# A change to a kernel

A Trainium2 kernel in raw Bass. Each change is traced through the code before it is run; then its result is given, and at the end why.

## The inputs

From the reference program:

~~~python
kernel_name = 'mk_decoder_preln_d2_seqx_r8_70d41b'
~~~

The reference program's inputs, by name, type and shape:

~~~text
x: float32 [64, 128, 128]
ctx_1024: float32 [64, 77, 128]
mask_BxS2_ik0: int32 [64, 77]
L0_attn_w_qkv: float32 [384, 128]
L0_attn_b_qkv: float32 [384]
L0_attn_w_out: float32 [128, 128]
L0_attn_b_out: float32 [128]
L0_xattn_ln_g: float32 [128]
L0_xattn_ln_b: float32 [128]
L0_xattn_Wq: float32 [128, 1024]
L0_xattn_Wkv: float32 [128, 2048]
L0_xattn_Wm: float32 [128, 1024]
L0_xattn_Wo: float32 [1024, 128]
L0_xattn_bo: float32 [128]
L0_ffn_router_w: float32 [8, 128]
L0_ffn_w1: float32 [8, 128, 512]
L0_ffn_b1: float32 [8, 512]
L0_ffn_w2: float32 [8, 512, 128]
L0_ffn_b2: float32 [8, 128]
L1_attn_W1: float32 [128, 512]
L1_attn_b1: float32 [512]
L1_attn_W2: float32 [128, 128]
L1_attn_b2: float32 [128]
L1_attn_gamma: float32 [128]
L1_attn_beta: float32 [128]
L1_xattn_Wq: float32 [128, 128]
L1_xattn_bq: float32 [128]
L1_xattn_Wk: float32 [128, 128]
L1_xattn_bk: float32 [128]
L1_xattn_Wv: float32 [128, 128]
L1_xattn_bv: float32 [128]
L1_xattn_Wo: float32 [128, 128]
L1_xattn_bo: float32 [128]
L1_ffn_w_gate: float32 [352, 128]
L1_ffn_w_up: float32 [352, 128]
L1_ffn_w_down: float32 [128, 352]
~~~

## The kernel

This version passes the check below. Parts that the changes do not touch are left out, as marked.

~~~python
from contextlib import ExitStack
import numpy as np
import concourse.bass as bass
from concourse import mybir
F32 = mybir.dt.float32
BF16 = mybir.dt.bfloat16
I32 = mybir.dt.int32
U32 = mybir.dt.uint32
ALU = mybir.AluOpType
ACT = mybir.ActivationFunctionType
AX = mybir.AxisListType
B, S, D = 64, 128, 128
# ... lines 13 to 17 left out
E, FF = 8, 512
CAP = -(-3 * B * S // (2 * E))
# ... lines 20 to 23 left out
def due(value):
    return not isinstance(value, int) or value > 0
def inside(b):
    return not isinstance(b, int) or 0 <= b < B
class Memory:
# ... lines 29 to 36 left out
    def sbuf(self, name, shape, dt=F32):
        return self.ctx.enter_context(self.nc.sbuf_tensor(f"{self.stage}_{name}", list(shape), dt))
    def psum(self, name, shape, dt=F32):
        return self.ctx.enter_context(self.nc.psum_tensor(f"{self.stage}_{name}", list(shape), dt))
    def sem(self, name):
        self.sems.append(self.nc.alloc_semaphore(f"{self.stage}_{name}"))
        return self.sems[-1]
def over_sequences(eng, step, n=B, head=2, tail=2):
    for b in range(head):
        step(b, b % 2, False)
    with eng.Fori(head // 2, (n - tail) // 2) as j:
        for r in range(2):
            step(2 * j + r, r, False)
    for b in range(n - tail, n):
        step(b, b % 2, b == n - 1)
def load_all(nc, pairs, mem):
    sem = mem.sem("loaded")
# ... lines 54 to 62 left out
    def __init__(self, mem, name="ln"):
        self.stats = mem.sbuf(f"{name}_stats", [128, 2, 6])
        self.mv = mem.sbuf(f"{name}_mean_var", [128, 2, 2])
        self.var_eps = mem.sbuf(f"{name}_var_eps", [128, 2])
        self.rstd = mem.sbuf(f"{name}_rstd", [128, 2])
        self.xn = mem.sbuf(f"{name}_xn", [128, 2, D])
        self.stats_done = mem.sem(f"{name}_stats_done")
        self.moments_done = mem.sem(f"{name}_moments_done")
        self.eps_added = mem.sem(f"{name}_eps_added")
        self.rstd_done = mem.sem(f"{name}_rstd_done")
        self.xn_done = mem.sem(f"{name}_xn_done")
def norm_statistics(dve, ln, x, b, p):
    if due(b - 1):
        dve.wait_ge(ln.xn_done, b - 1)
    dve.bn_stats(ln.stats[:, p], x).then_inc(ln.stats_done, 1)
    dve.wait_ge(ln.stats_done, b + 1)
def norm_moments(dve, ln, p):
    dve.bn_aggr(ln.mv[:, p], ln.stats[:, p]).then_inc(ln.moments_done, 1)
def norm_rsqrt(pool, ln, consts, b, p):
    pool.wait_ge(ln.moments_done, b + 1)
    pool.tensor_tensor(ln.var_eps[:, p:p + 1], ln.mv[:, p, 1:2], consts.eps[:, 0:1], ALU.add)\
        .then_inc(ln.eps_added, 1)
    pool.wait_ge(ln.eps_added, b + 1)
    pool.tensor_tensor(ln.rstd[:, p:p + 1], ln.var_eps[:, p:p + 1], consts.minus_half[:, 0:1], ALU.pow)\
        .then_inc(ln.rstd_done, 1)
def norm_apply(dve, ln, x, b, p):
    dve.wait_ge(ln.rstd_done, b + 1)
    dve.tensor_scalar(ln.xn[:, p], x, ln.mv[:, p, 0:1], ln.rstd[:, p:p + 1], ALU.subtract, ALU.mult)\
        .then_inc(ln.xn_done, 1)
def stage_causal_attention(nc, X, w, consts):
    with ExitStack() as ctx:
        mem = Memory(nc, ctx, "a")
# ... lines 95 to 106 left out
        xT = mem.sbuf("xT", [128, 128])
# ... lines 108 to 122 left out
        pm = mem.psum("pm", [128, 512])
        p_xT, p_v, p_y = pf[:, 0:128], pm[:, 0:128], pm[:, 128:256]
        ready = mem.sem("ready")
        xT_made, xT_copied = mem.sem("xT_made"), mem.sem("xT_copied")
# ... lines 127 to 134 left out
        y_made, y_added, bo_added = mem.sem("y_made"), mem.sem("y_added"), mem.sem("bo_added")
        ln = NormBuffers(mem, "ln")
        with nc.Block() as block:
            @block.tensor
            def _(pe):
                def transpose_x(b, p):
                    pe.wait_ge(ln.xn_done, b + 1)
                    if due(4 * b):
                        pe.wait_ge(turned, 4 * b)
                    pe.transpose(p_xT, ln.xn[:, p], consts.ident[:]).then_inc(xT_made, 1)
# ... lines 145 to 164 left out
                def transposes(b, p, u):
                    n = 4 * b + u
                    if u % 2:
                        pe.wait_ge(pn_odd, 2 * b + u // 2 + 1)
                    else:
                        pe.wait_ge(pn_even, 2 * b + u // 2 + 1)
                    if due(n - 1):
                        pe.wait_ge(prT_made, n - 1)
                    for g in range(NG):
                        last = pe.transpose(tr[:, u % 2, 128 * g:128 * g + 128], pn[:, u % 2, g], consts.ident[:])
                    last.then_inc(tr_made, 1)
# ... lines 176 to 186 left out
                def project_out(b):
                    pe.wait_ge(oT_made, b + 1)
                    pe.wait_ge(vx_made, b + 3 if not isinstance(b, int) else min(b + 3, B))
                    pe.matmul(p_y, oT[:], woT[:], start=True, stop=True).then_inc(y_made, 1)
                def step(b, p, last):
                    first = isinstance(b, int) and b == 0
                    ahead = not isinstance(b, int) or b + 2 < B
# ... lines 194 to 224 left out
            def _(dve):
                def rotate(b, p):
# ... lines 227 to 229 left out
                    for n in range(4):
                        dve.scalar_tensor_tensor(out=turn[:, n], in0=pf[:, 128 * n:128 * n + 128],
                                                 scalar=bias[:, n:n + 1], in1=rope[:, n], op0=ALU.add,
                                                 op1=ALU.mult).then_inc(turned, 1)
# ... lines 234 to 239 left out
                    dve.tensor_tensor(qk[:, p], t[:, :, 0], t[:, :, 1], ALU.add).then_inc(roped, 1)
                def spread_values(b, p):
                    dve.wait_ge(v_made, b + 1)
                    if due(4 * b - 4):
                        dve.wait_ge(pv_made, 4 * b - 4)
                    out = vx[:, p].rearrange("p u (g v d) -> p u v g d", v=NU, d=DH)
                    for u in range(NU):
                        pick = lambda t: t.rearrange("p (g u d) -> p u g d", u=NU, d=DH)[:, u]
                        op = dve.tensor_tensor(out[:, u, u], pick(p_v), pick(bv[:]), ALU.add)
                    op.then_inc(vx_made, 1)
                def lowest(b, u):
                    n = 4 * b + u
                    if due(n - 1):
                        dve.wait_ge(exped, n - 1)
                    dve.wait_ge(scored, n + 1)
                    dve.tensor_reduce(low[:, u % 2], sc[:, u % 2].rearrange("p (g k) -> p g k", g=NG),
                                      AX.X, ALU.min).then_inc(low_found, 1)
# ... lines 257 to 265 left out
                def divide_odd(b, u):
# ... lines 267 to 270 left out
                    dve.tensor_tensor(pn[:, 1, :, 0:128], pr[:, 1],
                                      rec[:, 1].unsqueeze(2).broadcast_to([128, NG, 128]), ALU.mult)\
                        .then_inc(pn_odd, 1)
                def copy_out(b):
                    if due(b):
                        dve.wait_ge(y_made, b)
                    dve.wait_ge(pv_made, 4 * b + 4)
                    dve.tensor_copy(oT[:], po[:, 0:128]).then_inc(oT_made, 1)
                def residual(b):
                    dve.wait_ge(bo_added, b + 1)
# ... lines 281 to 298 stand in the diff
                    divide_odd(b, 3)
                    if inside(b + 1):
                        lowest(b + 1, 1)
                    if inside(b - 1):
                        residual(b - 1)
                    if inside(b + 2):
# ... lines 305 to 310 stand in the diff
                        norm_apply(dve, ln, X[:, b + 3], b + 3, 1 - p)
                    if last:
                        copy_out(b)
                        residual(b)
# ... lines 315 to 317 left out
                for b in (0, 1, 2):
                    norm_statistics(dve, ln, X[:, b], b, b % 2)
                    norm_moments(dve, ln, b % 2)
                    if due(b - 1):
                        dve.wait_ge(xT_made, b - 1)
# ... lines 323 to 332 left out
            def _(act):
                def copy_xT(b):
# ... lines 335 to 338 left out
                    act.wait_ge(xT_made, b + 1)
                    act.activation(xT[:], p_xT, ACT.Copy).then_inc(xT_copied, 1)
# ... lines 341 to 353 left out
                def copy_probs(b, u):
# ... lines 355 to 357 left out
                    act.activation(prT[:, u % 2], tr[:, u % 2].rearrange("p (g k) -> p g k", g=NG),
                                   ACT.Copy).then_inc(prT_made, 1)
                def step(b, p, last):
                    for u in range(NU):
                        if u < 2:
                            exponentials(b, u + 2)
                        elif inside(b + 1):
                            exponentials(b + 1, u - 2)
                        copy_probs(b, u)
                        if u == 1 and inside(b + 2):
                            copy_xT(b + 2)
# ... lines 369 to 374 left out
            def _(pool):
                def spread_keys(b, p, u):
# ... lines 377 to 379 left out
                    pool.tensor_tensor(kx[:, p, u], qk[:, p, 1].unsqueeze(1).broadcast_to([128, NG, 128]),
                                       hsel[:, NG * u:NG * u + NG].unsqueeze(2).broadcast_to([128, NG, 128]),
                                       ALU.mult).then_inc(kx_made, 1)
# ... lines 383 to 390 left out
                def add_bias(b):
                    pool.wait_ge(ln.xn_done, b + 1)
                    pool.tensor_tensor(X[:, b], X[:, b], bo[:], ALU.add).then_inc(bo_added, 1)
# ... lines 394 to 414 left out
def stage_memory_attention(nc, X, w, consts):
    NP = XH // 2
    KN = S + CK
    with ExitStack() as ctx:
        mem = Memory(nc, ctx, "b")
# ... lines 420 to 434 left out
        xT = mem.sbuf("xT", [128, 128])
# ... lines 436 to 450 left out
        pm = mem.psum("pm", [128, 512])
# ... lines 452 to 454 left out
        xT_made, xT_copied = mem.sem("xT_made"), mem.sem("xT_copied")
# ... lines 456 to 461 left out
        y_made, y_added, x_written = mem.sem("y_made"), mem.sem("y_added"), mem.sem("x_written")
        ln = NormBuffers(mem, "ln")
# ... lines 464 to 468 left out
        with nc.Block() as block:
# ... lines 470 to 475 left out
                def step(b, p, last):
                    load(b, p)
# ... lines 478 to 480 left out
                def transpose_x(b, p):
                    pe.wait_ge(ln2.xn_done, b + 1)
                    if due(b - 2):
                        pe.wait_ge(y_added, b - 2)
                    pe.transpose(p_xT, ln2.xn[:, p], consts.ident[:]).then_inc(xT_made, 1)
# ... lines 486 to 519 left out
                def transposes(b, i):
                    n = NP * b + i
                    pe.wait_ge(normed, 2 * n + 2)
                    if due(NP // 2 * b + i // 2):
                        pe.wait_ge(prT_odd if i % 2 else prT_even, NP // 2 * b + i // 2)
                    for h in range(2):
                        for t in range(2):
                            o = 256 * h + 128 * t
                            last = pe.transpose(tr[:, i % 2, o:o + 128], pn[:, i % 2, h, 128 * t:128 * t + 128],
                                                consts.ident[:])
                    last.then_inc(tr_made, 1)
# ... lines 531 to 582 left out
            def _(dve):
                def lowest(b, i):
                    n = NP * b + i
                    if due(n - 1):
                        dve.wait_ge(exped, n - 1)
                    dve.wait_ge(scored, n + 1)
                    dve.tensor_reduce(low[:, i % 2], sc[:, i % 2, 0:2 * KN].rearrange("p (h k) -> p h k", h=2),
                                      AX.X, ALU.min).then_inc(low_found, 1)
# ... lines 591 to 614 left out
                def step(b, p, last):
                    ahead = not isinstance(b, int) or b + 2 < B
# ... lines 617 to 665 left out
            def _(act):
                def copy_xT(b):
                    if due(NC_ * b):
                        act.wait_ge(pj_made, NC_ * b)
                    act.wait_ge(xT_made, b + 1)
                    act.activation(xT[:], p_xT, ACT.Identity, bias=gain[:, 1:2], scale=gain[:, 0:1])\
                        .then_inc(xT_copied, 1)
# ... lines 673 to 712 left out
                def copy_out(b, half):
                    if half == 0:
                        if due(b):
                            act.wait_ge(y_made, b)
                    act.wait_ge(pv_made, NP * b + 4 * half + 4)
                    act.activation(oT[:, 4 * half:4 * half + 4], po[:].rearrange("p (i q) -> p i q", i=4),
                                   ACT.Copy).then_inc(oT_made, 1)
# ... lines 720 to 745 left out
            def _(pool):
                def step(b, p, last):
                    if not isinstance(b, int) or b + 2 < B:
                        norm_rsqrt(pool, ln, consts, b + 2, p)
                        norm_rsqrt(pool, ln2, consts, b + 2, p)
                for b in (0, 1):
                    norm_rsqrt(pool, ln, consts, b, b)
                    norm_rsqrt(pool, ln2, consts, b, b)
                over_sequences(pool, step)
def stage_route(nc, X, w, consts, routed):
    XN, gate, put_slot, get_slot, buf = routed
    EB = E * B
    with ExitStack() as ctx:
        mem = Memory(nc, ctx, "r")
        rwT = mem.sbuf("rwT", [128, E])
        tri = mem.sbuf("tri", [128, 128])
        rank = mem.sbuf("rank", [128, E])
# ... lines 763 to 769 stand in the diff
        top = mem.sbuf("top", [128, B])
        total = mem.sbuf("total", [128, B])
        hit = mem.sbuf("hit", [128, B, E])
        one_hot = mem.sbuf("one_hot", [128, B, E])
        counts = [mem.sbuf("counts0", [128, B + 1, E]), mem.sbuf("counts1", [128, B + 1, E])]
        place = mem.sbuf("place", [128, B, E])
        pos = mem.sbuf("pos", [128, B])
        start = mem.sbuf("start", [128, B])
# ... lines 778 to 784 stand in the diff
        logits_made, logits_copied = mem.sem("logits_made"), mem.sem("logits_copied")
        zeroed, buf_zeroed = mem.sem("zeroed"), mem.sem("buf_zeroed")
# ... lines 787 to 793 stand in the diff
            def _(sp):
                sp.wait_ge(zeroed, 1)
                for n in range(rows.shape[0]):
# ... lines 797 to 816 stand in the diff
                pe.matmul(p_all[:, 0:EB], ones[:], flat, start=True, stop=True)
# ... lines 818 to 861 stand in the diff
                    op.then_inc(routing, 1)
# ... lines 863 to 869 stand in the diff
                chain(dve.tensor_reduce(total[:], hit[:], AX.X, ALU.add))
                chain(dve.tensor_reduce(top[:], hit[:], AX.X, ALU.max))
                chain(dve.tensor_tensor(hit[:], hit[:], wide(top), ALU.is_equal))
                chain(dve.tensor_tensor(hit[:], hit[:], per_expert(rank), ALU.mult))
                chain(dve.reciprocal(total[:], total[:]))
                chain(dve.tensor_tensor(total[:], total[:], top[:], ALU.mult))
# ... lines 876 to 892 left out
                chain(dve.tensor_tensor(hit[:], one_hot[:], per_expert(base), ALU.mult))
                chain(dve.tensor_reduce(start[:], hit[:], AX.X, ALU.add))
                chain(dve.tensor_scalar(kept[:], pos[:], CAP + 0.5, None, ALU.is_lt))
                chain(dve.tensor_tensor(gate[:], total[:], kept[:], ALU.mult))
                chain(dve.tensor_tensor(slot[:], start[:], pos[:], ALU.add))
                chain(dve.tensor_scalar(kept[:], kept[:], -float(1 << 20), float(1 << 20), ALU.mult, ALU.add))
                chain(dve.tensor_tensor(kept[:], kept[:], slot[:], ALU.add))
                chain(dve.tensor_copy(put_slot[:], kept[:]))
                chain(dve.tensor_scalar(pos[:], pos[:], float(CAP), None, ALU.min))
                chain(dve.tensor_tensor(slot[:], start[:], pos[:], ALU.add))
# ... lines 903 to 914 stand in the diff
                    pool.indirect_dma_start(out=buf, out_offset=bass.IndirectOffsetOnAxis(ap=put_slot[:, b:b + 1], axis=0),
                                            in_=XN[:, b], in_offset=None, bounds_check=E * CAP - 1,
                                            oob_is_err=False).then_inc(scattered, 16)
                pool.wait_ge(scattered, 16 * B)
def stage_experts(nc, w, consts, buf, answers):
    T = 4
    G = CAP // (128 * T)
    NF = FF // 128
    with ExitStack() as ctx:
        mem = Memory(nc, ctx, "e")
# ... lines 925 to 927 left out
        b2 = mem.sbuf("b2", [128, 2, 128])
        xr = mem.sbuf("xr", [128, 2, T, 128])
        xT = mem.sbuf("xT", [128, 2, 512])
        hT = mem.sbuf("hT", [128, 2, NF, 512])
        yr = mem.sbuf("yr", [128, 2, T, 128])
        px = mem.psum("px", [128, 2, 512])
        ph = mem.psum("ph", [128, 4, 512])
        py = mem.psum("py", [128, 2, 512])
        w_loaded = [mem.sem("w_loaded0"), mem.sem("w_loaded1")]
        x_loaded = [mem.sem("x_loaded0"), mem.sem("x_loaded1")]
        xT_made, xT_copied = mem.sem("xT_made"), mem.sem("xT_copied")
        h_made, h_done = mem.sem("h_made"), mem.sem("h_done")
        y_made, y_done = mem.sem("y_made"), mem.sem("y_done")
        stored = [mem.sem("stored0"), mem.sem("stored1")]
        N = 2 * G
# ... lines 943 to 948 left out
        with nc.Block() as block:
            @block.sync
            def _(sp):
                def body(j):
                    for r in range(2):
                        e = 2 * j + r
                        if due(N * (j - 1) + G * (r + 1)):
                            sp.wait_ge(y_made, N * (j - 1) + G * (r + 1))
                        if due(N * (j - 1) + G * (r + 1)):
                            sp.wait_ge(y_done, N * (j - 1) + G * (r + 1))
# ... lines 959 to 962 left out
                        sp.dma_start(b2[:, r], w["e_b2"][e].unsqueeze(0).broadcast_to([128, D])).then_inc(w_loaded[r], 16)
                        for g in range(G):
                            k = G * r + g
                            n = N * j + k
                            if due(n - 1):
                                sp.wait_ge(xT_made, n - 1)
# ... lines 969 to 971 left out
                def store(n, ring):
                    sp.wait_ge(y_done, n + 1)
                    sp.dma_start(y_rows[n], yr[:, ring]).then_inc(stored[ring], 16)
                over_pairs(sp, body)
                store(N * E // 2 - 1, 1)
                for s in stored:
                    sp.wait_ge(s, 16 * (E // 2) * G)
            @block.tensor
            def _(pe):
                def transposes(j, k):
                    n = N * j + k
                    if due(16 * (G * j + k // 2 + 1)):
                        pe.wait_ge(x_loaded[k % 2], 16 * (G * j + k // 2 + 1))
                    if due(n - 1):
                        pe.wait_ge(xT_copied, n - 1)
                    for t in range(T):
                        last = pe.transpose(px[:, k % 2, 128 * t:128 * t + 128], xr[:, k % 2, t], consts.ident[:])
                    last.then_inc(xT_made, 1)
                def up(j, k):
# ... lines 991 to 995 left out
                    pe.wait_ge(xT_copied, n + 1)
# ... lines 997 to 1001 left out
                def down(j, k):
                    n = N * j + k
                    r = (k // G) % 2
                    if due(n - 1):
                        pe.wait_ge(y_done, n - 1)
                    pe.wait_ge(h_done, NF * n + NF)
                    for t in range(T):
                        for f in range(NF):
                            last = pe.matmul(py[:, k % 2, 128 * t:128 * t + 128], hT[:, k % 2, f, 128 * t:128 * t + 128],
                                             w2[:, r, f], start=f == 0, stop=f == NF - 1)
                    last.then_inc(y_made, 1)
                def body(j):
# ... lines 1014 to 1021 stand in the diff
                    for k in range(N):
                        n = N * j + k
                        r = k // G
                        if due(n - 1):
                            act.wait_ge(y_made, n - 1)
                        if k % G == 0:
# ... lines 1028 to 1033 left out
                over_pairs(act, body)
            @block.vector
            def _(dve):
                def copy_xT(j, k):
                    if due(NF * (N * j + k - 1)):
                        dve.wait_ge(h_made, NF * (N * j + k - 1))
                    dve.wait_ge(xT_made, N * j + k + 1)
                    dve.tensor_copy(xT[:, k % 2], px[:, k % 2]).then_inc(xT_copied, 1)
                def body(j):
                    for k in range(N):
                        n = N * j + k
                        copy_xT(j, k)
                        if due(16 * (G * j + k // 2)):
                            dve.wait_ge(stored[k % 2], 16 * (G * j + k // 2))
                        dve.wait_ge(y_made, n + 1)
                        dve.tensor_tensor(yr[:, k % 2], py[:, k % 2].rearrange("p (t d) -> p t d", t=T),
                                          b2[:, k // G].unsqueeze(1).broadcast_to([128, T, 128]), ALU.add)\
                            .then_inc(y_done, 1)
                over_pairs(dve, body)
def stage_combine(nc, X, consts, gate, get_slot, answers):
    with ExitStack() as ctx:
        mem = Memory(nc, ctx, "c")
        RING = 4
        y = mem.sbuf("y", [128, RING, D])
        fetched = [mem.sem(f"fetched{n}") for n in range(RING)]
        added = mem.sem("added")
        with nc.Block() as block:
# ... lines 1061 to 1070 left out
            def _(dve):
                for b in range(B):
                    dve.wait_ge(fetched[b % RING], 16 * (b // RING + 1))
                    dve.scalar_tensor_tensor(out=X[:, b], in0=y[:, b % RING], scalar=gate[:, b:b + 1],
                                             in1=X[:, b], op0=ALU.mult, op1=ALU.add).then_inc(added, 1)
def stage_moe(nc, X, w, consts):
    with ExitStack() as ctx:
        mem = Memory(nc, ctx, "m")
# ... lines 1079 to 1082 left out
        with ExitStack() as ctx2:
            XN = Memory(nc, ctx2, "m").sbuf("XN", [128, B, D])
# ... lines 1085 to 1087 left out
def stage_silu_attention(nc, X, w, consts):
    with ExitStack() as ctx:
        mem = Memory(nc, ctx, "d")
# ... lines 1091 to 1094 left out
        b2 = mem.sbuf("b2", [128, 128])
# ... lines 1096 to 1100 left out
        xT = mem.sbuf("xT", [128, 2, 128])
# ... lines 1102 to 1114 left out
        pm = mem.psum("pm", [128, 512])
        pz = mem.psum("pz", [128, 512])
        py = mem.psum("py", [128, 512])
# ... lines 1118 to 1120 left out
        xT_made, xT_copied = mem.sem("xT_made"), mem.sem("xT_copied")
# ... lines 1122 to 1128 left out
        y_made, y_added, b2_added = mem.sem("y_made"), mem.sem("y_added"), mem.sem("b2_added")
        ln = NormBuffers(mem, "ln")
        ln2 = NormBuffers(mem, "ln2")
        steps = dict(n=B + 2, head=4, tail=6)
        with nc.Block() as block:
            @block.tensor
            def _(pe):
                def transpose_x(b, p):
                    pe.wait_ge(ln.xn_done, b + 1)
                    if due(b):
                        pe.wait_ge(xT_copied, b)
                    pe.transpose(p_xT, ln.xn[:, p], consts.ident[:]).then_inc(xT_made, 1)
                def project_qk(b, p):
                    if due(2 * b):
                        pe.wait_ge(qk_acted, 2 * b)
                    pe.wait_ge(xT_copied, b + 1)
                    pe.matmul(pqk[:, 0:128], w1[:, 2], xT[:, p], start=True, stop=True)
                    pe.matmul(pqk[:, 128:256], w1[:, 3], xT[:, p], start=True, stop=True).then_inc(qk_made, 1)
                def project_uv(b, p):
                    pe.wait_ge(xT_copied, b + 1)
# ... lines 1149 to 1217 left out
            def _(act):
# ... lines 1219 to 1239 left out
                def spread_values(b, p):
                    act.wait_ge(vb_made, b + 1)
                    if due(4 * b - 4):
                        act.wait_ge(pv_made, 4 * b - 4)
                    o = vx[:, p].rearrange("p u (g v d) -> p u v g d", v=NU, d=DH)
                    i = vb[:].rearrange("p (g u d) -> p u g d", u=NU, d=DH)
                    for u in range(NU):
                        op = act.activation(o[:, u, u], i[:, u], ACT.Silu)
                    op.then_inc(vx_made, 1)
# ... lines 1249 to 1353 left out
            def _(pool):
# ... lines 1355 to 1361 left out
                def add_bias(b):
                    pool.wait_ge(ln.xn_done, b + 1)
                    pool.tensor_tensor(X[:, b], X[:, b], b2[:], ALU.add).then_inc(b2_added, 1)
                def step(b, p, last):
                    if inside(b):
                        add_bias(b)
                    if inside(b + 3):
                        norm_rsqrt(pool, ln, consts, b + 3, 1 - p)
                    if inside(b - 1):
                        norm_rsqrt(pool, ln2, consts, b - 1, 1 - p)
                    if inside(b + 2):
                        for u in range(3):
                            spread_queries(b + 2, p, u)
# ... lines 1375 to 1380 left out
def stage_context_attention(nc, X, w, consts):
    KP = 96
    with ExitStack() as ctx:
        mem = Memory(nc, ctx, "f")
# ... lines 1385 to 1399 left out
        xT = mem.sbuf("xT", [128, 128])
# ... lines 1401 to 1415 left out
        pm = mem.psum("pm", [128, 512])
# ... lines 1417 to 1419 left out
        xT_made, xT_copied = mem.sem("xT_made"), mem.sem("xT_copied")
# ... lines 1421 to 1428 left out
        y_made, y_added, bo_added = mem.sem("y_made"), mem.sem("y_added"), mem.sem("bo_added")
        ln = NormBuffers(mem, "ln")
        with nc.Block() as block:
            @block.sync
            def _(sp):
                def step(b, p, last):
                    if due(b - 1):
                        sp.wait_ge(v_made, b - 1)
                    sp.dma_start(cT[:, p], w["ctxT"][b]).then_inc(c_loaded[p], 16)
                over_sequences(sp, step)
            @block.tensor
            def _(pe):
                def transpose_x(b, p):
                    pe.wait_ge(ln.xn_done, b + 1)
                    if due(2 * b):
                        pe.wait_ge(qk_made, 2 * b)
                    pe.transpose(p_xT, ln.xn[:, p], consts.ident[:]).then_inc(xT_made, 1)
# ... lines 1446 to 1489 left out
                def project_out(b):
                    pe.wait_ge(oT_made, b + 1)
                    pe.wait_ge(vx_made, b + 3 if not isinstance(b, int) else min(b + 3, B))
                    pe.matmul(p_y, oT[:], woT[:], start=True, stop=True).then_inc(y_made, 1)
# ... lines 1494 to 1525 left out
            def _(dve):
                def biases(b, p):
                    if due(4 * b - 4):
                        dve.wait_ge(scored, 4 * b - 4)
                    dve.tensor_scalar(neg[:, p], allowed[:, b], 0.5, -NEG, ALU.is_lt, ALU.mult).then_inc(neg_made, 1)
# ... lines 1531 to 1535 left out
                    dve.tensor_scalar(kT[:, p], pf[:, 128:128 + CK], bias[:, 1:2], None, ALU.add).then_inc(qk_made, 1)
                def spread_values(b, p):
                    dve.wait_ge(v_made, b + 1)
                    if due(4 * b - 4):
                        dve.wait_ge(pv_made, 4 * b - 4)
                    out = vx[0:CK, p].rearrange("p u (g v d) -> p u v g d", v=NU, d=DH)
                    pick = lambda t: t.rearrange("p (g u d) -> p u g d", u=NU, d=DH)
                    for u in range(NU):
                        op = dve.tensor_tensor(out[:, u, u], pick(p_v)[:, u], pick(bv[0:CK])[:, u], ALU.add)
                    op.then_inc(vx_made, 1)
                def lowest(b, u):
                    n = 4 * b + u
                    if due(n - 1):
                        dve.wait_ge(exped, n - 1)
                    dve.wait_ge(scored, n + 1)
                    dve.tensor_reduce(low[:, u % 2], sc[:, u % 2, 0:NG * CK].rearrange("p (g k) -> p g k", g=NG),
                                      AX.X, ALU.min).then_inc(low_found, 1)
# ... lines 1553 to 1561 left out
                def divide_odd(b, u):
# ... lines 1563 to 1566 left out
                    dve.tensor_tensor(pn[:, 1, :, 0:CK], pr[:, 1],
                                      rec[:, 1].unsqueeze(2).broadcast_to([128, NG, CK]), ALU.mult)\
                        .then_inc(pn_odd, 1)
                def copy_out(b):
                    if due(b):
                        dve.wait_ge(y_made, b)
                    dve.wait_ge(pv_made, 4 * b + 4)
                    dve.tensor_scalar(oT[:], po[:, 0:128], valid[:, bass.ds(b, 1)], None, ALU.mult).then_inc(oT_made, 1)
                def residual(b):
                    dve.wait_ge(bo_added, b + 1)
# ... lines 1577 to 1594 stand in the diff
                    divide_odd(b, 3)
                    if inside(b + 1):
                        lowest(b + 1, 1)
                    if inside(b - 1):
# ... lines 1599 to 1601 left out
                    if inside(b + 1):
                        invert(b + 1, 0)
                        lowest(b + 1, 2)
                    if inside(b + 3):
                        dve.wait_ge(xT_made, b + 2)
# ... lines 1607 to 1616 left out
                for b in (0, 1, 2):
                    norm_statistics(dve, ln, X[:, b], b, b % 2)
                    norm_moments(dve, ln, b % 2)
                    if due(b - 1):
                        dve.wait_ge(xT_made, b - 1)
# ... lines 1622 to 1631 left out
            def _(act):
                def copy_xT(b):
                    if due(b):
                        act.wait_ge(proj_made, b)
                    act.wait_ge(xT_made, b + 1)
                    act.activation(xT[:], p_xT, ACT.Copy).then_inc(xT_copied, 1)
# ... lines 1638 to 1650 left out
                def copy_probs(b, u):
# ... lines 1652 to 1654 left out
                    act.activation(prT[0:KP, u % 2], tr[0:KP, u % 2].rearrange("p (g k) -> p g k", g=NG),
                                   ACT.Copy).then_inc(prT_made, 1)
                def step(b, p, last):
                    for u in range(NU):
                        if u < 2:
                            exponentials(b, u + 2)
                        elif inside(b + 1):
                            exponentials(b + 1, u - 2)
                        copy_probs(b, u)
                        if u == 1 and inside(b + 2):
                            copy_xT(b + 2)
# ... lines 1666 to 1672 left out
            def _(pool):
                def spread_keys(b, p, u):
# ... lines 1675 to 1677 left out
                    pool.tensor_tensor(kx[:, p, u], kT[:, p].unsqueeze(1).broadcast_to([128, NG, CK]),
                                       hsel[:, NG * u:NG * u + NG].unsqueeze(2).broadcast_to([128, NG, CK]),
                                       ALU.mult).then_inc(kx_made, 1)
# ... lines 1681 to 1688 left out
                def add_bias(b):
                    pool.wait_ge(ln.xn_done, b + 1)
                    pool.tensor_tensor(X[:, b], X[:, b], bo[:], ALU.add).then_inc(bo_added, 1)
# ... lines 1692 to 1766 left out
def stage_fp4_ffn(nc, X, w, consts):
    TILES = [(0, 128), (128, 128), (256, GI - 256)]
    with ExitStack() as ctx:
        mem = Memory(nc, ctx, "g")
# ... lines 1771 to 1774 left out
        xT = mem.sbuf("xT", [128, 128])
# ... lines 1776 to 1778 left out
        pm = mem.psum("pm", [128, 512])
# ... lines 1780 to 1782 left out
        py = mem.psum("py", [128, 512])
        xT_made, xT_copied = mem.sem("xT_made"), mem.sem("xT_copied")
        gu_made, gated_done, h_done = mem.sem("gu_made"), mem.sem("gated_done"), mem.sem("h_done")
        hT_made, hT_copied = mem.sem("hT_made"), mem.sem("hT_copied")
        y_made, y_added = mem.sem("y_made"), mem.sem("y_added")
        fx, fh = Fp4Buffers(mem, "fx", D), Fp4Buffers(mem, "fh", GI)
        ln = NormBuffers(mem, "ln")
        steps = dict(n=B + 2, head=2, tail=6)
        with nc.Block() as block:
            @block.tensor
            def _(pe):
# ... lines 1794 to 1803 left out
                def down(b, p):
# ... lines 1805 to 1816 left out
                def step(b, p, last):
                    if inside(b + 2):
                        up(b + 2, p)
                    if inside(b - 1):
                        down(b - 1, 1 - p)
# ... lines 1822 to 1843 left out
                def step(b, p, last):
                    if inside(b + 2):
                        copy_xT(b + 2)
                        gate(b + 2, p)
                    if inside(b - 1):
                        copy_hT(b - 1)
# ... lines 1850 to 1895 left out
                def step(b, p, last):
                    if inside(b + 4):
                        norm_rsqrt(pool, ln, consts, b + 4, p)
                    if inside(b + 3):
                        fp4_round(pool, fx, b + 3, 1 - p, xT_made)
                    if inside(b):
                        fp4_round(pool, fh, b, p, hT_made)
# ... lines 1903 to 1907 left out
def fp4_weights(nc, mem, w, wT, wdT, consts, tiles):
# ... lines 1909 to 1913 left out
    made, copied = mem.sem("made"), mem.sem("copied")
# ... lines 1915 to 1952 left out
        self.ident = mem.sbuf("ident", [128, 128])
        self.ident_bf = mem.sbuf("ident_bf", [128, 128], BF16)
        self.eps = mem.sbuf("eps", [128, 1])
        self.set = mem.sem("const_set")
        self.minus_half = mem.sbuf("minus_half", [128, 1])
STAGES = [stage_causal_attention, stage_memory_attention, stage_moe, stage_silu_attention,
          stage_context_attention, stage_fp4_ffn]
def build(nc, w, out):
    with ExitStack() as ctx:
        mem = Memory(nc, ctx, "all")
        w = w | {n: nc.dram_tensor(n, (E * CAP, D), F32, kind="Internal").ap() for n in ("scratch_x", "scratch_y")}
        X = mem.sbuf("X", [128, B, D])
        consts = Consts(mem)
# ... lines 1966 to 1977 left out
        stored = mem.sem("stored")
# ... lines 1979 to 2039 left out
~~~

## The check

Each version is built for the chip and then run in the instruction-level simulator with its race detector on. The run must end, and the outputs must be finite and agree with the reference within bounds. A version can fail by a data race, a semaphore race, a deadlock, NaN or inf, wrong values, a read of memory that it has not written, or a refusal by the build. The simulator fills memory that was never written with NaN and refuses most reads of bytes that still belong to an earlier tile.

## Change 1, to the kernel above

~~~diff
--- before.py
+++ after.py
@@ -281,18 +281,17 @@
                     dve.wait_ge(y_made, b + 1)
                     dve.tensor_tensor(X[:, b], p_y, X[:, b], ALU.add).then_inc(y_added, 1)
                 def step(b, p, last):
-                    lowest(b, 3)
                     invert(b, 1)
                     divide_odd(b, 1)
+                    lowest(b, 3)
                     if inside(b - 1):
                         copy_out(b - 1)
-                    if inside(b + 1):
-                        spread_values(b + 1, 1 - p)
                     invert(b, 2)
                     if inside(b + 3):
                         norm_statistics(dve, ln, X[:, b + 3], b + 3, 1 - p)
                     if inside(b + 1):
                         lowest(b + 1, 0)
+                        spread_values(b + 1, 1 - p)
                     if inside(b + 3):
                         norm_moments(dve, ln, 1 - p)
                     invert(b, 3)
@@ -305,6 +304,7 @@
                         rotate(b + 2, p)
                     if inside(b + 1):
                         invert(b + 1, 0)
+                    if inside(b + 1):
                         lowest(b + 1, 2)
                     if inside(b + 3):
                         dve.wait_ge(xT_made, b + 2)
@@ -763,7 +763,13 @@
         base = mem.sbuf("base", [128, E])
         load_all(nc, [(rwT[:], w["r_wT"]), (tri[:], w["tri"]), (rank[:], bcast(w["rank"])),
                       (base[:], bcast(w["base"]))], mem)
-        xT = mem.sbuf("xT", [128, 128])
+        NQ = 4
+        stats = mem.sbuf("stats", [128, 2, NQ, 6])
+        mv = mem.sbuf("mean_var", [128, 2, NQ, 2])
+        var_eps = mem.sbuf("var_eps", [128, 2, NQ])
+        rstd = mem.sbuf("rstd", [128, 2, NQ])
+        xn = mem.sbuf("xn", [128, 2, NQ, 128])
+        xT = mem.sbuf("xT", [128, 2, NQ, 128])
         logits = mem.sbuf("logits", [128, B, E])
         zeros = mem.sbuf("zeros", [128, 1024])
         ones = mem.sbuf("ones", [128, 128])
@@ -778,7 +784,7 @@
         kept = mem.sbuf("kept", [128, B])
         slot = mem.sbuf("slot", [128, B])
         pm = mem.psum("pm", [128, 2, 512])
-        pl = mem.psum("pl", [128, 512])
+        pl = mem.psum("pl", [128, 2, 512])
         p_all = mem.psum("p_all", [128, 512])
         p_pos = mem.psum("p_pos", [128, 512])
         xT_made, xT_copied = mem.sem("xT_made"), mem.sem("xT_copied")
@@ -787,7 +793,9 @@
         routing, exped, chosen = mem.sem("routing"), mem.sem("exped"), mem.sem("chosen")
         all_counted, placed, scattered = mem.sem("all_counted"), mem.sem("placed"), mem.sem("scattered")
         slots_made, kept_xn = mem.sem("slots_made"), mem.sem("kept_xn")
-        ln = NormBuffers(mem, "ln")
+        stats_done, moments_done = mem.sem("stats_done"), mem.sem("moments_done")
+        eps_added, rstd_done, xn_done = mem.sem("eps_added"), mem.sem("rstd_done"), mem.sem("xn_done")
+        groups = dict(n=B // NQ)
         rows = buf.rearrange("(n p m) d -> n p (m d)", p=128, m=1024 // D)
         with nc.Block() as block:
             @block.sync
@@ -797,20 +805,24 @@
                     sp.dma_start(rows[n], zeros[:]).then_inc(buf_zeroed, 16)
             @block.tensor
             def _(pe):
-                def transpose_x(b, p):
-                    if due(b - 1):
-                        pe.wait_ge(xT_copied, b - 1)
-                    pe.wait_ge(ln.xn_done, b + 1)
-                    pe.transpose(pm[:, p, 0:128], ln.xn[:, p], consts.ident[:]).then_inc(xT_made, 1)
-                def step(b, p, last):
+                def transposes(g, p):
+                    if due(g - 1):
+                        pe.wait_ge(xT_copied, g - 1)
+                    pe.wait_ge(xn_done, g + 1)
+                    for i in range(NQ):
+                        last = pe.transpose(pm[:, p, 128 * i:128 * i + 128], xn[:, p, i], consts.ident[:])
+                    last.then_inc(xT_made, 1)
+                def step(g, p, last):
                     if not last:
-                        transpose_x(b + 1, 1 - p)
-                    pe.wait_ge(xT_copied, b + 1)
-                    if due(b):
-                        pe.wait_ge(logits_copied, b)
-                    pe.matmul(pl[:, 0:E], xT[:], rwT[:], start=True, stop=True).then_inc(logits_made, 1)
-                transpose_x(0, 0)
-                over_sequences(pe, step)
+                        transposes(g + 1, 1 - p)
+                    pe.wait_ge(xT_copied, g + 1)
+                    if due(g - 1):
+                        pe.wait_ge(logits_copied, g - 1)
+                    for i in range(NQ):
+                        made = pe.matmul(pl[:, p, E * i:E * i + E], xT[:, p, i], rwT[:], start=True, stop=True)
+                    made.then_inc(logits_made, 1)
+                transposes(0, 0)
+                over_sequences(pe, step, **groups)
                 pe.wait_ge(zeroed, 2)
                 pe.wait_ge(chosen, 1)
                 flat = one_hot[:].rearrange("p b e -> p (b e)")
@@ -818,44 +830,56 @@
                 pe.matmul(p_pos[:, 0:EB], tri[:], flat, start=True, stop=True).then_inc(all_counted, 1)
             @block.scalar
             def _(act):
-                def step(b, p, last):
-                    if due(b):
-                        act.wait_ge(logits_made, b)
-                    act.wait_ge(xT_made, b + 1)
-                    act.activation(xT[:], pm[:, p, 0:128], ACT.Copy).then_inc(xT_copied, 1)
-                over_sequences(act, step)
+                def step(g, p, last):
+                    if due(g - 1):
+                        act.wait_ge(logits_made, g - 1)
+                    act.wait_ge(xT_made, g + 1)
+                    act.activation(xT[:, p], pm[:, p].rearrange("p (i t) -> p i t", i=NQ), ACT.Copy)\
+                        .then_inc(xT_copied, 1)
+                over_sequences(act, step, **groups)
                 act.wait_ge(routing, 2)
                 act.activation(hit[:], logits[:], ACT.Exp).then_inc(exped, 1)
             @block.vector
             def _(dve):
-                def step(b, p, last):
-                    ahead = not isinstance(b, int) or b + 2 < B
-                    if ahead:
-                        norm_statistics(dve, ln, X[:, b + 2], b + 2, p)
-                    dve.wait_ge(logits_made, b + 1)
-                    dve.tensor_scalar(logits[:, b], pl[:, 0:E], 0.0, None, ALU.add).then_inc(logits_copied, 1)
-                    if ahead:
-                        norm_moments(dve, ln, p)
-                        dve.wait_ge(xT_made, b + 1)
-                        dve.wait_ge(kept_xn, b + 1)
-                        norm_apply(dve, ln, X[:, b + 2], b + 2, p)
+                def statistics(g, p):
+                    for i in range(NQ):
+                        op = dve.bn_stats(stats[:, p, i], X[:, NQ * g + i])
+                    op.then_inc(stats_done, 1)
+                def moments(g, p):
+                    if due(g - 1):
+                        dve.wait_ge(xn_done, g - 1)
+                    dve.wait_ge(stats_done, g + 1)
+                    for i in range(NQ):
+                        op = dve.bn_aggr(mv[:, p, i], stats[:, p, i])
+                    op.then_inc(moments_done, 1)
+                def normalise(g, p):
+                    if due(g - 1):
+                        dve.wait_ge(kept_xn, g - 1)
+                    if due(g - 1):
+                        dve.wait_ge(xT_made, g - 1)
+                    dve.wait_ge(rstd_done, g + 1)
+                    for i in range(NQ):
+                        op = dve.tensor_scalar(xn[:, p, i], X[:, NQ * g + i], mv[:, p, i, 0:1],
+                                               rstd[:, p, i:i + 1], ALU.subtract, ALU.mult)
+                    op.then_inc(xn_done, 1)
+                def keep(g, p):
+                    dve.wait_ge(xn_done, g + 1)
+                    dve.tensor_scalar(XN[:, bass.ds(NQ * g, NQ)], xn[:, p], 1.0, None, ALU.mult).then_inc(kept_xn, 1)
+                def step(g, p, last):
                     if not last:
-                        keep(b + 1, 1 - p)
-                def keep(b, p):
-                    dve.wait_ge(ln.xn_done, b + 1)
-                    dve.tensor_scalar(XN[:, b], ln.xn[:, p], 1.0, None, ALU.mult).then_inc(kept_xn, 1)
+                        statistics(g + 1, 1 - p)
+                    normalise(g, p)
+                    if not last:
+                        moments(g + 1, 1 - p)
+                    keep(g, p)
+                    dve.wait_ge(logits_made, g + 1)
+                    dve.tensor_scalar(logits[:, bass.ds(NQ * g, NQ)], pl[:, p, 0:NQ * E].rearrange("p (i e) -> p i e", i=NQ),
+                                      0.0, None, ALU.add).then_inc(logits_copied, 1)
                 dve.memset(zeros[:], 0.0).then_inc(zeroed, 1)
                 dve.memset(ones[:], 1.0).then_inc(zeroed, 1)
-                for b in (0, 1):
-                    norm_statistics(dve, ln, X[:, b], b, b)
-                    norm_moments(dve, ln, b)
-                    if due(b - 1):
-                        dve.wait_ge(xT_made, b - 1)
-                    if due(b - 1):
-                        dve.wait_ge(kept_xn, b - 1)
-                    norm_apply(dve, ln, X[:, b], b, b)
-                keep(0, 0)
-                over_sequences(dve, step)
+                statistics(0, 0)
+                moments(0, 0)
+                over_sequences(dve, step, **groups)
                 done = [0]
                 def chain(op):
                     done[0] += 1
@@ -863,7 +887,7 @@
                     dve.wait_ge(routing, done[0])
                 wide = lambda t: t[:].unsqueeze(2).broadcast_to([128, B, E])
                 per_expert = lambda t: t[:].unsqueeze(1).broadcast_to([128, B, E])
-                dve.wait_ge(logits_copied, B)
+                dve.wait_ge(logits_copied, B // NQ)
                 chain(dve.tensor_reduce(top[:], logits[:], AX.X, ALU.max))
                 chain(dve.tensor_tensor(logits[:], logits[:], wide(top), ALU.subtract))
                 dve.wait_ge(exped, 1)
@@ -903,12 +927,16 @@
                 dve.tensor_copy(get_slot[:], slot[:]).then_inc(slots_made, 1)
             @block.gpsimd
             def _(pool):
-                for b in (0, 1):
-                    norm_rsqrt(pool, ln, consts, b, b)
-                def step(b, p, last):
-                    if not isinstance(b, int) or b + 2 < B:
-                        norm_rsqrt(pool, ln, consts, b + 2, p)
-                over_sequences(pool, step)
+                def step(g, p, last):
+                    if due(g - 1):
+                        pool.wait_ge(xn_done, g - 1)
+                    pool.wait_ge(moments_done, g + 1)
+                    pool.tensor_tensor(var_eps[:, p], mv[:, p, :, 1], consts.eps[:].broadcast_to([128, NQ]), ALU.add)\
+                        .then_inc(eps_added, 1)
+                    pool.wait_ge(eps_added, g + 1)
+                    pool.tensor_tensor(rstd[:, p], var_eps[:, p], consts.minus_half[:].broadcast_to([128, NQ]), ALU.pow)\
+                        .then_inc(rstd_done, 1)
+                over_sequences(pool, step, **groups)
                 pool.wait_ge(slots_made, 1)
                 pool.wait_ge(buf_zeroed, 16 * rows.shape[0])
                 for b in range(B):
@@ -1014,8 +1042,12 @@
                     for k in range(N):
                         transposes(j, k)
                         up(j, k)
-                        down(j, k)
+                        if k > 0:
+                            down(j, k - 1)
+                        elif not (isinstance(j, int) and j == 0):
+                            down(j - 1, N - 1)
                 over_pairs(pe, body)
+                down(E // 2 - 1, N - 1)
             @block.scalar
             def _(act):
                 def body(j):
@@ -1577,18 +1609,17 @@
                     dve.wait_ge(y_made, b + 1)
                     dve.tensor_tensor(X[:, b], p_y, X[:, b], ALU.add).then_inc(y_added, 1)
                 def step(b, p, last):
-                    lowest(b, 3)
                     invert(b, 1)
                     divide_odd(b, 1)
+                    lowest(b, 3)
                     if inside(b - 1):
                         copy_out(b - 1)
-                    if inside(b + 1):
-                        spread_values(b + 1, 1 - p)
                     invert(b, 2)
                     if inside(b + 3):
                         norm_statistics(dve, ln, X[:, b + 3], b + 3, 1 - p)
                     if inside(b + 1):
                         lowest(b + 1, 0)
+                        spread_values(b + 1, 1 - p)
                     if inside(b + 3):
                         norm_moments(dve, ln, 1 - p)
                     invert(b, 3)
~~~

### Trace

1. Hunks in diff order.
 - Causal attention, DVE `step`: `lowest(b, 3)` moves behind `divide_odd(b, 1)`, and `spread_values(b + 1, 1 - p)` moves behind `lowest(b + 1, 0)`. Touches `sc`, `low`, `vx`, `pm`, and the semaphores `low_found`, `vx_made`.
 - Same step: one `if inside(b + 1)` is split in two.
 - Route buffers: `NQ = 4`; new `stats`, `mv`, `var_eps`, `rstd`, `xn` [128,2,4,128], `xT` [128,2,4,128]; `pl` grows to two banks; `NormBuffers` is replaced by five semaphores; `groups` gives n = 16.
 - Route PE: `transposes(g, p)` of four blocks into bank `pm[:, p]`; four matmuls per group into `pl[:, p]`.
 - Route ACT: one copy of a whole bank per group.
 - Route DVE: `statistics`, `moments`, `normalise`, `keep`, and a new step with no software lookahead for `normalise`.
 - Route DVE tail: `logits_copied` is awaited at `B // NQ` = 16.
 - Route Pool: `var_eps` and `rstd` per group.
 - Experts PE: `down` lags one position, with a final `down(E // 2 - 1, N - 1)`.
 - Context attention, DVE `step`: the same move as in causal attention.

2. Causal attention. `project_out(b - 1)` waits for `vx_made` at b + 2, which `spread_values(b + 1)` supplies. That call now stands behind `lowest(b + 1, 0)`, which waits for `scored` at 4b + 5. Could the PE place `project_out(b - 1)` ahead of the scores of (b + 1, 0)? The PE step is in lines left out, so this stays undecided. On the DVE, `residual(b - 1)` still follows `spread_values(b + 1)`, so that visible chain is consistent. The split `if` changes nothing.

3. Route, space and operands. `xn` and `xT` take 4 KiB each per partition against 1.5 KiB together before, which is small growth. PSUM holds `pm` 2, `pl` 2, `p_all` 1, `p_pos` 1: six of eight banks. Pool operands `mv[:, p, :, 1]`, `consts.eps[:].broadcast_to([128, NQ])` and `var_eps[:, p]` are all [128, 4] and in SBUF, which suits an engine without PSUM access.

4. Route, slot reuse. `normalise(g)` overwrites `xn[:, p]`, last used by group g - 2. It waits for `kept_xn` at g - 1, which is `keep(g - 2)`, and for `xT_made` at g - 1, which is `transposes(g - 2)`. Both readers are covered. `moments(g + 1)` waits for `xn_done` at g, so `normalise(g - 1)` has released `mv[:, 1 - p]`; the Pool read of group g - 1 ended before `rstd_done` reached g, on which that normalise waited. `statistics(g + 1)` overwrites `stats` read by `moments(g - 1)`; the same `rstd_done` at g orders it.

5. Route, PSUM. The four matmuls of a group each have `start=True` in one bank at columns 8i to 8i + 7. The Trainium skill's PSUM page says such a start clears only written bits, not data, and none of these outputs is accumulated later, so the earlier columns survive. PE writes `pl[:, 1 - p]` while DVE reads `pl[:, p]`: different banks. Reuse waits for `logits_copied` at g - 1. Likewise `pm[:, p]` is rewritten only after `xT_copied` at g - 1, and `xT[:, p]` only after `logits_made` at g - 1. No race appears there.

6. Route, loop order by hand. `over_sequences` with n = 16 runs g = 0, 1, then 2 to 13 in the loop, then 14, 15 with `last` true at 15. Question: does every wait in trip 0 have a supplier that can be reached?
 - DVE prelude: `statistics(0, 0)`, `moments(0, 0)`; `stats_done` = 1, `moments_done` = 1. There is no `normalise` in the prelude.
 - Pool g = 0: `moments_done` 1 met; `eps_added` = 1, `rstd_done` = 1.
 - DVE g = 0: `statistics(1, 1)`; `normalise(0, 0)` meets `rstd_done` 1 and raises `xn_done` to 1; `moments(1, 1)` raises `moments_done` to 2; `keep(0, 0)` raises `kept_xn` to 1. Next comes `dve.wait_ge(logits_made, g + 1)`, that is `logits_made` >= 1.
 - PE: `transposes(0, 0)` waits for `xn_done` 1, is met, and raises `xT_made` to 1.
 - ACT g = 0: copies and raises `xT_copied` to 1.
 - PE step 0: `if not last:` holds, so `transposes(g + 1, 1 - p)` is `transposes(1, 1)`, with `pe.wait_ge(xn_done, g + 1)` for g = 1: `xn_done` >= 2.

7. Who raises `xn_done` to 2? Only `normalise(1, 1)`, in DVE step 1, behind the DVE wait for `logits_made` 1. Who raises `logits_made` to 1? Only `made.then_inc(logits_made, 1)` in PE step 0, behind `transposes(1, 1)`. The PE stands at `xn_done` 1 of 2 and the DVE at `logits_made` 0 of 1. Each engine takes its own waits in program order; the TensorE reordering that the Trainium skill's TensorE page describes concerns LDWEIGHTS pulled ahead of matmuls, not a matmul passing a wait for a semaphore. Pool finishes g = 1 (`rstd_done` = 2) and then waits for `moments_done` 3; ACT waits for `xT_made` 2. Nobody else increments either semaphore, so the cycle is closed.

8. The removed code, as a check of this reading. Its prelude normalised sequences 0 and 1 before the loop, and step b normalised b + 2 after the wait for `logits_made` b + 1. At b = 0 the PE's transpose of sequence 1 found `xn_done` already 2. The new code dropped that lead but kept the PE's lookahead. This confirms step 7.

9. Experts. PE order is now `transposes(0)`, `up(0)`, `transposes(1)`, `up(1)`, `down(0)`. `up(1)` waits `pe.wait_ge(xT_copied, n + 1)` = 2. DVE runs `copy_xT` for n = 0, then `dve.wait_ge(y_made, n + 1)` = 1, and only afterwards `copy_xT` for n = 1. `y_made` 1 comes from `down(0)`, behind `up(1)`. This is a second cycle of the same kind: `xT_copied` stays at 1. It lies in a later stage and would not be reached. The indices themselves are whole: k = 0 handles the previous trip's last position and the final call handles the last.

10. Context attention repeats step 2; its PE order is also left out.

11. Weighing. Hunk one is uncertain but could only add an earlier stall of the same kind. The route cycle is certain on every schedule, at its first group, and the experts cycle stands behind it. No race, range fault or illegal operand was found ahead of it. The forecast is that the run stops in a deadlock in the routing stage, with PE on `xn_done` >= 2 and DVE on `logits_made` >= 1.

Verdict before the run: it deadlocks (chance of passing: 2 in 100).

### Result

The version deadlocked.

~~~text
DeadlockException: Deadlock detected!
simulate(): machine quiescent with 41 timeline(s) still parked — deadlock:
  core 0 I-4952: parked on SemWait { wait: SyncWait { sync_type: semaphore, id: 121, ant_name: Some("r_xn_done"), wait_mode: sem_ge_imm, wait_value: Some(2), wait_reg: None }, receive_overhead_ns: 29 }
  core 0 I-5040: parked on SemWait { wait: SyncWait { sync_type: semaphore, id: 103, ant_name: Some("r_xT_made"), wait_mode: sem_ge_imm, wait_value: Some(2), wait_reg: None }, receive_overhead_ns: 8 }
  core 0 I-5100: parked on SemWait { wait: SyncWait { sync_type: semaphore, id: 105, ant_name: Some("r_logits_made"), wait_mode: sem_ge_imm, wait_value: Some(1), wait_reg: None }, receive_overhead_ns: 7 }
[cut]
~~~

## Trying a fix

Steps 6 and 7 found it: PE parks on `r_xn_done` 2, DVE on `r_logits_made` 1, ACT on `r_xT_made` 2; the rest is cut. DVE must copy logits one group late. Step 9's `y_made` cycle needs the same lag; moving DVE work keeps both PE lookaheads.

~~~diff
--- before.py
+++ after.py
@@ -866,4 +866,8 @@
                     dve.wait_ge(xn_done, g + 1)
                     dve.tensor_scalar(XN[:, bass.ds(NQ * g, NQ)], xn[:, p], 1.0, None, ALU.mult).then_inc(kept_xn, 1)
+                def copy_logits(g, p):
+                    dve.wait_ge(logits_made, g + 1)
+                    dve.tensor_scalar(logits[:, bass.ds(NQ * g, NQ)], pl[:, p, 0:NQ * E].rearrange("p (i e) -> p i e", i=NQ),
+                                      0.0, None, ALU.add).then_inc(logits_copied, 1)
                 def step(g, p, last):
                     if not last:
@@ -873,7 +877,6 @@
                         moments(g + 1, 1 - p)
                     keep(g, p)
-                    dve.wait_ge(logits_made, g + 1)
-                    dve.tensor_scalar(logits[:, bass.ds(NQ * g, NQ)], pl[:, p, 0:NQ * E].rearrange("p (i e) -> p i e", i=NQ),
-                                      0.0, None, ALU.add).then_inc(logits_copied, 1)
+                    if inside(g - 1):
+                        copy_logits(g - 1, 1 - p)
                 dve.memset(zeros[:], 0.0).then_inc(zeroed, 1)
                 dve.memset(ones[:], 1.0).then_inc(zeroed, 1)
@@ -881,4 +884,5 @@
                 moments(0, 0)
                 over_sequences(dve, step, **groups)
+                copy_logits(B // NQ - 1, 1)
                 done = [0]
                 def chain(op):
@@ -1072,15 +1076,21 @@
                     dve.wait_ge(xT_made, N * j + k + 1)
                     dve.tensor_copy(xT[:, k % 2], px[:, k % 2]).then_inc(xT_copied, 1)
+                def finish(j, k):
+                    n = N * j + k
+                    if due(16 * (G * j + k // 2)):
+                        dve.wait_ge(stored[k % 2], 16 * (G * j + k // 2))
+                    dve.wait_ge(y_made, n + 1)
+                    dve.tensor_tensor(yr[:, k % 2], py[:, k % 2].rearrange("p (t d) -> p t d", t=T),
+                                      b2[:, k // G].unsqueeze(1).broadcast_to([128, T, 128]), ALU.add)\
+                        .then_inc(y_done, 1)
                 def body(j):
                     for k in range(N):
-                        n = N * j + k
                         copy_xT(j, k)
-                        if due(16 * (G * j + k // 2)):
-                            dve.wait_ge(stored[k % 2], 16 * (G * j + k // 2))
-                        dve.wait_ge(y_made, n + 1)
-                        dve.tensor_tensor(yr[:, k % 2], py[:, k % 2].rearrange("p (t d) -> p t d", t=T),
-                                          b2[:, k // G].unsqueeze(1).broadcast_to([128, T, 128]), ALU.add)\
-                            .then_inc(y_done, 1)
+                        if k > 0:
+                            finish(j, k - 1)
+                        elif not (isinstance(j, int) and j == 0):
+                            finish(j - 1, N - 1)
                 over_pairs(dve, body)
+                finish(E // 2 - 1, N - 1)
 def stage_combine(nc, X, consts, gate, get_slot, answers):
     with ExitStack() as ctx:
~~~

DVE step 1 now raises `xn_done` to 2 before awaiting `logits_made` 1, and the last copy brings `logits_copied` to 16. In the experts, `copy_xT` of position 1 precedes the wait for `y_made` 1; both rings still hold two slots. No memory is added. The risk is in left-out lines: the SP store order, the `ph` waits in `up`, and context attention's PE order. Causal attention's similar move got past its stage, so a pass is likely. Chance of passing: 84 in 100.

The patched version passed the check.

The run confirms the two DVE lags together, neither alone; the patched version was not run on a chip. It cures both cycles and adds no wait. The cause's "DVE must copy logits one group late" is too strong: normalising a group ahead would also do. In the DVE's program order, `pl` and `py` results are read one position later than in the failed version. The forecast's risks in left-out lines were guesses, which the pass leaves unread.

## Why change 1 failed

The deciding rule comes from the code: where the PE waits for the next position's input before it makes its current result, the DVE has to supply that input before it waits for that result. In routing, the removed lead in normalising protected these lines. In the experts, `down(j, k)` stood directly behind `up(j, k)`, so `y_made` never depended on the next `copy_xT`. The counts close the routing cycle whatever the timing, so a chip running these streams would hang too (not run).

The trace in hindsight. The forecast was right. Steps 6 and 7 decided it, and both hold. Step 9's second cycle recounts correctly, but the failing run did not reach it. The patched version keeps the lagged `down` and delays the bias addition by one position, in `finish`, so `copy_xT` for n = 1 comes before the wait for `y_made` 1. Steps 2 and 10 rested on PE lines left out. The patched version leaves both attention reorderings in place and passed, which settles that doubt for this check.

To carry over. When a software-pipelined loop is regrouped, or one engine's call is lagged, compare the lookahead of each pair of engines. Count the first trip by hand, and check that the increment an engine needs does not stand behind its partner's wait for that engine's own later instruction.
